# A change to a kernel

A Trainium2 kernel in raw Bass for eight cores. Each change is traced through the code before it is run; then its result is given, and at the end why.

## The inputs

From the reference program:

~~~python
kernel_name = 'mk_sandwich_d1_jaxref_1024_3c224f'
def setup_inputs(seed: int = 0):
    np.random.seed(seed)
    _w = jnp.asarray
    def _L0_attn_setup():
        import jax, jax.numpy as jnp
        import numpy as np
        D_MODEL = 1024
        NUM_HEADS = 16
        D_K = D_MODEL // NUM_HEADS
        key = jax.random.key(seed)
        ks = jax.random.split(key, 9)
        s = 1.0 / np.sqrt(D_MODEL)
        x = jax.random.normal(ks[0], (2, 2048, D_MODEL), dtype=jnp.float32)
        Wq = jax.random.uniform(ks[1], (D_MODEL, D_MODEL), jnp.float32, -s, s)
        bq = jax.random.uniform(ks[2], (D_MODEL,), jnp.float32, -s, s)
        Wk = jax.random.uniform(ks[3], (D_MODEL, D_MODEL), jnp.float32, -s, s)
        bk = jax.random.uniform(ks[4], (D_MODEL,), jnp.float32, -s, s)
        Wv = jax.random.uniform(ks[5], (D_MODEL, D_MODEL), jnp.float32, -s, s)
        bv = jax.random.uniform(ks[6], (D_MODEL,), jnp.float32, -s, s)
        Wo = jax.random.uniform(ks[7], (D_MODEL, D_MODEL), jnp.float32, -s, s)
        bo = jax.random.uniform(ks[8], (D_MODEL,), jnp.float32, -s, s)
        return {'x': x, 'Wq': Wq, 'bq': bq, 'Wk': Wk, 'bk': bk, 'Wv': Wv, 'bv': bv, 'Wo': Wo, 'bo': bo}
    _L0_attn_in = _L0_attn_setup()
    def _L0_ffn_setup():
        import jax, jax.numpy as jnp
        import numpy as np
        DIM = 1024
        HIDDEN = 3072
        SCALE = 1.0 / 127.0
        def _dequant(w_int, dtype):
            return w_int.astype(dtype) * jnp.asarray(SCALE, dtype)
        key = jax.random.key(seed)
        k_x, k_g, k_u, k_d = jax.random.split(key, 4)
        x = jax.random.normal(k_x, (4, 2048, DIM), dtype=jnp.float32)
        w_gate = jax.random.randint(k_g, (HIDDEN, DIM), -127, 128, dtype=jnp.int32)
        w_up = jax.random.randint(k_u, (HIDDEN, DIM), -127, 128, dtype=jnp.int32)
        w_down = jax.random.randint(k_d, (DIM, HIDDEN), -127, 128, dtype=jnp.int32)
        return {'x': x, 'w_gate': w_gate, 'w_up': w_up, 'w_down': w_down}
    _L0_ffn_in = _L0_ffn_setup()
    _d = {
        "L0_attn_x": _L0_attn_in["x"],
        "L0_attn_Wq": _L0_attn_in["Wq"],
        "L0_attn_bq": _L0_attn_in["bq"],
        "L0_attn_Wk": _L0_attn_in["Wk"],
        "L0_attn_bk": _L0_attn_in["bk"],
        "L0_attn_Wv": _L0_attn_in["Wv"],
        "L0_attn_bv": _L0_attn_in["bv"],
        "L0_attn_Wo": _L0_attn_in["Wo"],
        "L0_attn_bo": _L0_attn_in["bo"],
        "L0_ffn_w_gate": _L0_ffn_in["w_gate"],
        "L0_ffn_w_up": _L0_ffn_in["w_up"],
        "L0_ffn_w_down": _L0_ffn_in["w_down"],
    }
    _x0 = _d["L0_attn_x"]
    _d["L0_attn_x"] = jax.random.normal(jax.random.fold_in(jax.random.key(seed), 1), (32, 2048, 1024), dtype=_x0.dtype)
    del _x0
    return _d
~~~

## The kernel

This version passes the check below. Parts that the changes do not touch are left out, as marked.

~~~python
import contextlib
import numpy as np
import concourse.bass as bass
import concourse.mybir as mybir
from concourse.bass_utils import run_bass_kernel_spmd
F32 = mybir.dt.float32
BF16 = mybir.dt.bfloat16
I32 = mybir.dt.int32
AF = mybir.ActivationFunctionType
ALU = mybir.AluOpType
D = 1024
S = 2048
NSEQ = 4
FF = 3072
EPS = 1e-5
QSC = 1.0 / 127.0
NPAIR = 8
NHC = FF // 128
RING = 5
class Sem:
    def __init__(self, name):
        self.name = name
        self.count = 0
        self.handle = None
class Queues:
    def __init__(self):
        self.steps = {k: [] for k in ("sync", "tensor", "vector", "scalar", "gpsimd")}
        self.sems = []
        self.eng = {k: self.sem("q_" + k) for k in ("tensor", "vector", "scalar", "gpsimd")}
    def sem(self, name):
        s = Sem(name)
        self.sems.append(s)
        return s
    def put(self, engine, fn, after, sem=None, amt=1):
        toks = [t for t in after if t is not None]
        self.steps[engine].append((fn, toks, sem, amt))
        if sem is None:
            return None
        sem.count += amt
        return (sem, sem.count)
    def pe(self, fn, after=(), sig=False):
        return self.put("tensor", fn, after, self.eng["tensor"] if sig else None)
    def dve(self, fn, after=()):
        return self.put("vector", fn, after, self.eng["vector"])
    def act(self, fn, after=()):
        return self.put("scalar", fn, after, self.eng["scalar"])
    def pool(self, fn, after=()):
        return self.put("gpsimd", fn, after, self.eng["gpsimd"])
    def dma(self, fn, sem, after=(), engine="sync"):
        return self.put(engine, fn, after, sem, 16)
    def emit(self, nc, es):
        for s in self.sems:
            s.handle = es.enter_context(nc.semaphore(s.name))
        block = es.enter_context(nc.Block())
        def body_of(steps):
            def body(eng):
                held = {}
                for fn, toks, sem, amt in steps:
# ... lines 59 to 63 left out
                    if sem is not None:
                        inst.then_inc(sem.handle, amt)
            return body
        for name, opener in (("sync", block.sync), ("tensor", block.tensor),
# ... lines 68 to 70 left out
class Chunk:
    def __init__(self, go, units=()):
        self.go = go
        self.units = list(units)
def build_program(nseq=NSEQ):
    nblk = 4 * nseq
    nc = bass.Bass("TRN2", target_bir_lowering=False)
    dram = lambda n, shp, d, kind="Internal": nc.dram_tensor(n, shp, d, kind=kind).ap()
    X = dram("x", [nseq * S, D], F32, "ExternalInput")
    OUT = dram("out", [nseq * S, D], F32, "ExternalOutput")
    WSRC = {k: dram("w" + k, [4, 128, 2048], F32, "ExternalInput") for k in "kqvo"}
    WGU = dram("wgu", [NHC, 128, 2048], I32, "ExternalInput")
    WDN = dram("wdn", [128, NHC * D], I32, "ExternalInput")
    BKT = dram("bkt", [128, 8], F32, "ExternalInput")
    BQT = dram("bqt", [128, 8], F32, "ExternalInput")
    BV = dram("bv", [1, D], F32, "ExternalInput")
    BO = dram("bo", [1, D], F32, "ExternalInput")
    WBF = {k: dram("w" + k + "_bf", [4, 128, 2048], BF16) for k in "kqvo"}
    WGUB = dram("wgu_bf", [NHC, 128, 2048], BF16)
    KD = dram("k_d", [nseq * NPAIR, 128, S], BF16)
    VD = dram("v_d", [nseq * NPAIR, 128, 16 * 192], BF16)
    QD = dram("q_d", [nblk * NPAIR, 128, 512], BF16)
    X1D = dram("x1_d", [nseq * S, D], F32)
    es = contextlib.ExitStack()
    sb = lambda n, shp, d: es.enter_context(nc.sbuf_tensor(n, shp, d)).ap()
    wd_t = sb("wd_t", [128, NHC * D], BF16)
    ring = sb("ring", [128, RING * 2048], BF16)
# ... lines 98 to 102 left out
    KVW = 2048 + 512 + 16 * 192
    kv_t = sb("kv_t", [128, 2 * KVW], BF16)
    xin = sb("xin", [128, 2 * D], F32)
    lnb = sb("lnb", [128, 3 * D], BF16)
    xr = sb("xr", [128, 2 * D], F32)
# ... lines 108 to 123 left out
    NST = 6
# ... lines 125 to 128 left out
    ps = es.enter_context(nc.psum_tensor("ps", [128, 4096], F32)).ap()
# ... lines 130 to 139 left out
    q.dve(lambda e: e.memset(vst, 1.0))
    s_b = [q.sem("s_b%d" % i) for i in range(4)]
    t_bk = q.dma(lambda e: e.dma_start(out=bkt, in_=BKT), s_b[0])
    t_bq = q.dma(lambda e: e.dma_start(out=bqt, in_=BQT), s_b[1])
    cast_tok = {}
    def cast(key, dst, src):
        sem = q.sem("c_%s%d" % key)
        cast_tok[key] = q.dma(lambda e: e.dma_start(out=dst, in_=src), sem, engine="gpsimd")
    def cast_w(k, u):
        cast((k, u), WBF[k][u], WSRC[k][u])
    def cast_gu(u):
        cast(("g", u), WGUB[u], WGU[u])
    def cast_wd(u):
        c0, c1 = u * 2048, (u + 1) * 2048
        cast(("d", u), wd_t[:, c0:c1], WDN[:, c0:c1])
    def load_vo_bias():
        a = q.dma(lambda e: e.dma_start(out=bvb, in_=BV.broadcast_to([128, D])), s_b[2],
                  engine="gpsimd")
        b = q.dma(lambda e: e.dma_start(out=bob, in_=BO.broadcast_to([128, D])), s_b[3],
                  engine="gpsimd")
        return a, b
    s_ring = [q.sem("s_ring%d" % i) for i in range(RING)]
    unit_order = []
    unit_uses = {}
    unit_slot = {}
    unit_tok = {}
    slot_free = [None] * RING
    ring_state = {"loaded": 0, "released": 0}
    def load_units():
        while (ring_state["loaded"] < len(unit_order)
               and ring_state["loaded"] - ring_state["released"] < RING):
            k = ring_state["loaded"]
            key = unit_order[k]
            slot = k % RING
            kind, _, u = key
            src = WGUB[u] if kind == "g" else WBF[kind][u]
            unit_slot[key] = slot
            unit_tok[key] = q.dma(
                lambda e, slot=slot, src=src: e.dma_start(
                    out=ring[:, slot * 2048:(slot + 1) * 2048], in_=src),
                s_ring[slot], [slot_free[slot], cast_tok[(kind, u)]])
            ring_state["loaded"] += 1
    def unit_ap(key):
        s0 = unit_slot[key] * 2048
        return ring[:, s0:s0 + 2048]
    def unit_done(key, tok):
        unit_uses[key] -= 1
        if unit_uses[key] == 0:
            slot_free[unit_slot[key]] = tok
            ring_state["released"] += 1
            load_units()
    bank_free = [[] for _ in range(8)]
    fill = {"banks": [6, 7], "i": 0}
    def next_bank():
        b = fill["banks"][fill["i"] % len(fill["banks"])]
        fill["i"] += 1
        return b
    bg = []
    def pump(n):
        for _ in range(n):
            if not bg:
                return
            task = bg.pop(0)
            if next(task["gen"], None) is None:
                task["done"] = True
            else:
                bg.insert(min(1, len(bg)), task)
    def start_task(gen):
        task = {"gen": gen, "done": False}
        bg.append(task)
        return task
    def ensure(task):
        stuck = 0
        while not task["done"]:
            made = next(task["gen"], None)
            if made is None:
                task["done"] = True
                bg.remove(task)
            stuck = 0 if made else stuck + 1
            assert stuck < 4, "a task waits for a tile that is still held"
    st_i = {"n": 0}
    st_free = [None] * NST
    def stats(src, after):
        k = st_i["n"] % NST
        st_i["n"] += 1
        b0 = bst[:, 12 * k:12 * k + 6]
        b1 = bst[:, 12 * k + 6:12 * k + 12]
        ball = bst[:, 12 * k:12 * k + 12].rearrange("p (g x) -> p g x", x=6)
        m2 = mv[:, 2 * k:2 * k + 2]
        q.dve(lambda e: e.bn_stats(b0, src[:, 0:512]), list(after) + [st_free[k]])
        t = q.dve(lambda e: e.bn_stats(b1, src[:, 512:1024]))
        t = q.dve(lambda e: e.bn_aggr(m2, ball), [t])
        return k, t
    def rstd(k, t, scale):
        v = mv[:, 2 * k + 1:2 * k + 2]
        ve = rs[:, 2 * k:2 * k + 1]
        r = rs[:, 2 * k + 1:2 * k + 2]
        t = q.pool(lambda e: e.tensor_scalar(ve, v, scale, EPS, ALU.mult, ALU.add), [t, t_nh])
        return q.pool(lambda e: e.tensor_tensor(r, ve, nhalf, ALU.pow), [t])
# ... lines 239 to 242 left out
    lnb_sets = {1: [0, 1, 2], 3: [1, 2]}
    def lnb_slot(which):
        free = [sl for sl in lnb_sets[which] if not lnb_held[sl]]
        return free[0] if free else None
    def apply_ln(k, t, src, sl):
        lnb_held[sl] = True
        dst = lnb[:, sl * D:(sl + 1) * D]
        t = q.dve(lambda e: e.tensor_scalar(dst, src, mean_of(k), rstd_of(k),
                                            ALU.subtract, ALU.mult), [t, lnb_free[sl]])
        return t
    s_xin = [q.sem("s_xin%d" % i) for i in range(2)]
    xin_free = [None, None]
    ln1_res = {}
    def ln1_task(blk, t4):
        n = 4 * blk + t4
        sl = n % 2
        if t4 >= 2:
            ensure(ln1_tasks[blk][t4 - 2])
        xs = xin[:, sl * D:(sl + 1) * D]
        row = 128 * n
        tl = q.dma(lambda e: e.dma_start(out=xs, in_=X[row:row + 128, :]), s_xin[sl],
                   [xin_free[sl]])
        yield 1
        k, t = stats(xs, [tl])
        t = rstd(k, t, 1.0)
        yield 1
        while lnb_slot(1) is None or (t4 > 0 and not ln1_tasks[blk][t4 - 1]["done"]):
            yield 0
        lsl = lnb_slot(1)
        t = apply_ln(k, t, xs, lsl)
        xin_free[sl] = t
        st_free[k] = t
        ln1_res[(blk, t4)] = (lsl, t)
    fm_free = {}
    def transpose_chunk(get, dst, t4, fm_tok, on_scalar):
        def go():
            lsl, tin = get()
            b = next_bank()
            for c in range(8):
                o = ps_bf[:, 1024 * b + 128 * c:1024 * b + 128 * (c + 1)]
                i = lnb[:, lsl * D + 128 * c:lsl * D + 128 * (c + 1)]
                tp = q.pe(lambda e, o=o, i=i: e.transpose(o, i, ident),
                          [tin, t_id] + bank_free[b] if c == 0 else (), sig=(c == 7))
            lnb_free[lsl] = tp
            lnb_held[lsl] = False
            src = ps_bf[:, 1024 * b:1024 * (b + 1)].rearrange("p (c t) -> p c t", t=128)
            out = dst.rearrange("p (c t) -> p c t", t=512)[:, :, 128 * t4:128 * (t4 + 1)]
            w = [tp] + fm_free.get(id(dst), [])
            if on_scalar:
                te = q.act(lambda e: e.activation(out, src, AF.Copy), w)
            else:
                te = q.dve(lambda e: e.tensor_copy(out, src), w)
            bank_free[b] = [te]
            fm_tok.append(te)
        return Chunk(go)
# ... lines 298 to 304 left out
    ln1_tok = {}
    for blk in range(nblk):
        ln1_tok[blk] = []
# ... lines 308 to 312 left out
    def t1_chunk(blk, t4, tasks):
        def get():
            ensure(tasks[t4])
            return ln1_res[(blk, t4)]
        return transpose_chunk(get, ln1_fm[blk], t4, ln1_tok[blk], True)
    def kq_chunk(kind, blk, oc):
        key = (kind, blk, oc // 2)
        def go():
            b = next_bank()
            w = unit_ap(key)
            fm = ln1_fm[blk]
            for di in range(8):
                o0 = (oc % 2) * 1024 + di * 128
                tp = q.pe(lambda e, o0=o0, di=di: e.matmul(
                    bank(b), w[:, o0:o0 + 128], fm[:, di * 512:(di + 1) * 512],
                    start=(di == 0), stop=(di == 7)),
                    [unit_tok[key]] + ln1_tok[blk] + bank_free[b] if di == 0 else (),
                    sig=(di == 7))
            unit_done(key, tp)
            if kind == "q" and oc == 7:
                fm_free[id(fm)] = [tp]
                if 1 <= blk <= 3:
                    h_gate.append(tp)
            sl = kst_n["n"] % 2
            kst_n["n"] += 1
            dst = kst[:, sl * 512:(sl + 1) * 512]
            bias = (bkt if kind == "k" else bqt)[:, oc:oc + 1]
            te = q.act(lambda e: e.activation(dst, bank(b), AF.Identity, bias=bias),
                       [tp, kst_tok[sl], t_bk, t_bq])
            bank_free[b] = [te]
            s, g = blk // 4, blk % 4
            if kind == "k":
                d = KD[s * NPAIR + oc][:, g * 512:(g + 1) * 512]
            else:
                d = QD[blk * NPAIR + oc]
            kst_tok[sl] = q.dma(lambda e: e.dma_start(out=d, in_=dst), s_kst[sl], [te])
        return Chunk(go, [key])
    def v_chunk(blk, n, t4):
        keys = [("v", blk, 2 * n), ("v", blk, 2 * n + 1)]
        def go():
            b = next_bank()
            fm = ln1_fm[blk]
            for di in range(8):
                w = unit_ap(keys[di // 4])
                d0 = (di % 4) * 512
                tp = q.pe(lambda e, w=w, d0=d0, di=di: e.matmul(
                    bank(b), fm[:, di * 512 + t4 * 128:di * 512 + (t4 + 1) * 128],
                    w[:, d0:d0 + 512], start=(di == 0), stop=(di == 7)),
                    [unit_tok[keys[0]], unit_tok[keys[1]]] + ln1_tok[blk] + bank_free[b]
                    if di == 0 else (), sig=(di == 7))
            unit_done(keys[0], tp)
            unit_done(keys[1], tp)
            sl = vst_n["n"] % 2
            vst_n["n"] += 1
            dst = vst[:, sl * 768:(sl + 1) * 768]
            heads = lambda a: a.rearrange("p (j x c) -> p j x c", x=2, c=64)
            dh = dst.rearrange("p (j x c) -> p j x c", x=3, c=64)[:, :, 0:3:2, :]
            te = q.dve(lambda e: e.tensor_tensor(
                dh, heads(bank(b)), heads(bvb[:, n * 512:(n + 1) * 512]), ALU.add),
                [tp, vst_tok[sl], t_bv[0]])
            bank_free[b] = [te]
            s, kt = blk // 4, 4 * (blk % 4) + t4
            p0 = s * NPAIR + 4 * n
            d = VD[p0:p0 + 4, :, kt * 192:(kt + 1) * 192].rearrange("j p c -> p j c")
            vst_tok[sl] = q.dma(lambda e: e.dma_start(
                out=d, in_=dst.rearrange("p (j c) -> p j c", c=192)), s_vst[sl], [te])
        return Chunk(go, keys)
    def kv_chunks(blk):
        return ([kq_chunk("k", blk, oc) for oc in range(8)]
                + [v_chunk(blk, n, t4) for n in range(2) for t4 in range(4)])
    def q_chunks(blk):
        return [kq_chunk("q", blk, oc) for oc in range(8)]
    s_xr = [q.sem("s_xr%d" % i) for i in range(2)]
    s_x1s = [q.sem("s_x1s%d" % i) for i in range(2)]
    xr_free = [[], []]
    of_free = [None] * 3
    of_task = [None] * 3
    of_slot = {}
    of_n = {"n": 0}
    def of_take(who):
        sl = of_n["n"] % 3
        of_n["n"] += 1
        if of_task[sl] is not None:
            ensure(of_task[sl])
        of_slot[who] = sl
    def of_ap(who):
        sl = of_slot[who]
        return of_t[:, sl * D:(sl + 1) * D]
    x1_stored = {}
    lno_res = {}
    ln3_tok = {}
    o_tok = {}
    mrk_tok = {}
    def lno_task(blk, t4):
        n = 4 * blk + t4
        sl = n % 2
        if t4 >= 2:
            ensure(lno_tasks[(blk, t4 - 2)])
        osl = of_slot[("o", blk, t4)]
        ot = of_ap(("o", blk, t4))
        xs = xr[:, sl * D:(sl + 1) * D]
        row = 128 * n
        mr = mrk[:, n % 16:n % 16 + 1]
        tl = q.dma(lambda e: e.dma_start(out=xs, in_=X[row:row + 128, :]), s_xr[sl],
                   xr_free[sl])
        k, t = stats(ot, o_tok[(blk, t4)])
        t = rstd(k, t, 1.0)
        mrk_tok[(blk, t4)] = q.pool(
            lambda e: e.tensor_tensor(mr, mean_of(k), rstd_of(k), ALU.mult), [t])
        yield 1
        t = q.dve(lambda e: e.scalar_tensor_tensor(xs, ot, rstd_of(k), xs, ALU.mult, ALU.add),
                  [t, tl])
        of_free[osl] = t
        st_free[k] = mrk_tok[(blk, t4)]
        ts = q.dma(lambda e: e.dma_start(out=X1D[row:row + 128, :], in_=xs), s_x1s[sl], [t])
        x1_stored[(blk, t4)] = ts
        yield 1
        k3, t = stats(xs, [t])
        t = rstd(k3, t, 1.0)
        yield 1
        while lnb_slot(3) is None or (t4 > 0 and not lno_tasks[(blk, t4 - 1)]["done"]):
            yield 0
        lsl = lnb_slot(3)
        t = apply_ln(k3, t, xs, lsl)
        st_free[k3] = t
        xr_free[sl] = [ts, t]
        lno_res[(blk, t4)] = (lsl, t)
    lno_tasks = {}
    def o_chunk(blk, t4, n):
        keys = [("o", blk, 2 * n), ("o", blk, 2 * n + 1)]
        def go():
            if t4 == 0 and n == 0:
                for task in norm_tasks[blk]:
                    ensure(task)
            b = next_bank()
            for di in range(8):
                w = unit_ap(keys[di // 4])
                d0 = (di % 4) * 512
                tp = q.pe(lambda e, w=w, d0=d0, di=di: e.matmul(
                    bank(b), attn_t[:, di * 512 + t4 * 128:di * 512 + (t4 + 1) * 128],
                    w[:, d0:d0 + 512], start=(di == 0), stop=(di == 7)),
                    [unit_tok[keys[0]], unit_tok[keys[1]]] + attn_tok[blk] + bank_free[b]
                    if di == 0 else (), sig=(di == 7))
            unit_done(keys[0], tp)
            unit_done(keys[1], tp)
            if t4 == 3 and n == 1:
                attn_free.append(tp)
            who = ("o", blk, t4)
            if n == 0:
                of_take(who)
            dst = of_ap(who)[:, n * 512:(n + 1) * 512]
            te = q.dve(lambda e: e.tensor_tensor(dst, bank(b), bob[:, n * 512:(n + 1) * 512],
                                                 ALU.add), [tp, t_bv[1], of_free[of_slot[who]]])
            bank_free[b] = [te]
            o_tok.setdefault((blk, t4), []).append(te)
            if n == 1:
                lno_tasks[(blk, t4)] = start_task(lno_task(blk, t4))
                of_task[of_slot[who]] = lno_tasks[(blk, t4)]
        return Chunk(go, keys)
    def t3_chunk(blk, t4):
        def get():
            ensure(lno_tasks[(blk, t4)])
            return lno_res[(blk, t4)]
        ln3_tok.setdefault(blk, [])
        return transpose_chunk(get, ln3_t, t4, ln3_tok[blk], False)
# ... lines 478 to 482 left out
    def gu_chunk(blk, hc, which):
        key = ("g", blk, hc)
        def go():
            b = next_bank()
            w = unit_ap(key)
            for di in range(8):
                o0 = which * 1024 + di * 128
                tp = q.pe(lambda e, o0=o0, di=di: e.matmul(
                    bank(b), w[:, o0:o0 + 128], ln3_t[:, di * 512:(di + 1) * 512],
                    start=(di == 0), stop=(di == 7)),
                    [unit_tok[key]] + ln3_tok[blk] + bank_free[b] if di == 0 else (),
                    sig=(di == 7))
            unit_done(key, tp)
            sl = hc % 2
            th = th_t[:, sl * 512:(sl + 1) * 512]
            if which == 0:
                tt = q.act(lambda e: e.activation(th, bank(b), AF.Tanh, scale=0.5 * QSC),
                           [tp, th_free[sl]])
                t1 = q.dve(lambda e: e.scalar_tensor_tensor(
                    t1_t, th, 1.0, bank(b), ALU.add, ALU.mult), [tt, t1_free[0]])
                th_free[sl] = t1
                bank_free[b] = [t1]
                gate["t1"] = t1
            else:
                dst = h_t[:, hc * 512:(hc + 1) * 512]
                te = q.dve(lambda e: e.scalar_tensor_tensor(
                    dst, t1_t, 0.5 * QSC * QSC, bank(b), ALU.mult, ALU.mult),
                    [tp, gate["t1"]] + h_gate + h_free)
                t1_free[0] = te
                bank_free[b] = [te]
                h_tok[blk] = te
                if hc == NHC - 1:
                    fm_free[id(ln3_t)] = [tp]
        return Chunk(go, [key])
    def gu_chunks(blk):
        return [gu_chunk(blk, hc, which) for hc in range(NHC) for which in range(2)]
    s_xf = [q.sem("s_xf%d" % i) for i in range(2)]
# ... lines 520 to 524 left out
    def fin_task(blk, t4):
        n = 4 * blk + t4
        sl = n % 2
        fsl = of_slot[("f", blk, t4)]
        ft = of_ap(("f", blk, t4))
        xs = xf[:, sl * D:(sl + 1) * D]
        row = 128 * n
# ... lines 532 to 538 left out
        tm = q.pool(lambda e: e.tensor_tensor(m, m, r4, ALU.mult), [t])
        tm = q.pool(lambda e: e.tensor_tensor(m, m, mr, ALU.add), [tm, mrk_tok[(blk, t4)]])
        yield 1
        t = q.dve(lambda e: e.scalar_tensor_tensor(xs, ft, r4, xs, ALU.mult, ALU.add),
                  [t, xf_tok[(blk, t4)]])
        of_free[fsl] = t
        yield 1
        t = q.dve(lambda e: e.tensor_scalar(xs, xs, m, None, ALU.subtract), [t, tm])
        st_free[k] = t
        xf_free[sl] = q.dma(lambda e: e.dma_start(out=OUT[row:row + 128, :], in_=xs),
                            s_out[sl], [t])
    def d_chunks(blk, t4):
        state = {}
        def piece(n, third):
            def go():
                sl = (4 * blk + t4) % 2
                if third == 0:
                    state["b"] = next_bank()
                    if n == 0:
                        if (blk, t4 - 2) in fin_tasks:
                            ensure(fin_tasks[(blk, t4 - 2)])
                        of_take(("f", blk, t4))
                        row = 128 * (4 * blk + t4)
                        xs = xf[:, sl * D:(sl + 1) * D]
                        xf_tok[(blk, t4)] = q.dma(
                            lambda e: e.dma_start(out=xs, in_=X1D[row:row + 128, :]),
                            s_xf[sl], [xf_free[sl], x1_stored[(blk, t4)]])
                b = state["b"]
                for hc in range(8 * third, 8 * third + 8):
                    tp = q.pe(lambda e, hc=hc: e.matmul(
                        bank(b), h_t[:, hc * 512 + t4 * 128:hc * 512 + (t4 + 1) * 128],
                        wd_t[:, hc * D + n * 512:hc * D + (n + 1) * 512],
                        start=(hc == 0), stop=(hc == NHC - 1)),
                        [h_tok[blk]] + [cast_tok[("d", i)] for i in range(12)] + bank_free[b]
                        if hc == 0 else (), sig=(hc == NHC - 1))
                if third == 2:
                    if t4 == 3 and n == 1:
                        h_free[:] = [tp]
                    who = ("f", blk, t4)
                    dst = of_ap(who)[:, n * 512:(n + 1) * 512]
                    te = q.act(lambda e: e.activation(dst, bank(b), AF.Copy),
                               [tp, of_free[of_slot[who]]])
                    bank_free[b] = [te]
                    f_tok.setdefault((blk, t4), []).append(te)
                    if n == 1:
                        fin_tasks[(blk, t4)] = start_task(fin_task(blk, t4))
                        of_task[of_slot[who]] = fin_tasks[(blk, t4)]
            return Chunk(go)
        return [piece(n, third) for n in range(2) for third in range(3)]
    s_kv = [q.sem("s_kv%d" % i) for i in range(2)]
    kv_free = [None, None]
    kv_tok = {}
    attn_tok = {}
    attn_free = []
    norm_tasks = {}
    npairs = nblk * NPAIR
    s_tok = [[], []]
    e_free = [None] * 4
    exp_tok = {}
    pv_free = {"a": [], "b": []}
    on_free = [None]
    def kv_load(P):
        if P >= npairs:
            return
        blk, pr = P // NPAIR, P % NPAIR
        sl = P % 2
        base = sl * KVW
        src = (blk // 4) * NPAIR + pr
        w = [kv_free[sl]] + kst_tok + vst_tok
        q.dma(lambda e: e.dma_start(out=kv_t[:, base:base + 2048], in_=KD[src]), s_kv[sl], w)
        q.dma(lambda e: e.dma_start(out=kv_t[:, base + 2048:base + 2560],
                                    in_=QD[blk * NPAIR + pr]), s_kv[sl])
        kv_tok[P] = q.dma(lambda e: e.dma_start(out=kv_t[:, base + 2560:base + KVW],
                                                in_=VD[src]), s_kv[sl])
    def qk_step(i):
        P = i // 8
        base = (P % 2) * KVW
        for j in range(2):
            kt = 2 * (i % 8) + j
            for hd in range(2):
                lo, hi = 64 * hd, 64 * hd + 64
                tp = q.pe(lambda e, lo=lo, hi=hi, kt=kt, j=j, hd=hd: e.matmul(
                    bank(2 * j + hd), kv_t[lo:hi, base + kt * 128:base + (kt + 1) * 128],
                    kv_t[lo:hi, base + 2048:base + 2560], start=True, stop=True),
                    [kv_tok[P]] + s_tok[j] if hd == 0 else (), sig=(hd == 1))
            sl = (2 * i + j) % 4
            te = q.act(lambda e, j=j, sl=sl: e.activation(
                e_t[:, sl * 1024:(sl + 1) * 1024], ps[:, 1024 * j:1024 * (j + 1)],
                AF.Exp, scale=0.125), [tp, e_free[sl]])
            s_tok[j] = [te]
            exp_tok[2 * i + j] = (sl, te)
    def pv_step(i):
        P = i // 8
# ... lines 632 to 650 left out
    def epilogue(P, tp):
        blk, pr = P // NPAIR, P % NPAIR
# ... lines 653 to 664 left out
        def norm():
            yield 1
            for c in range(4):
                d = dn_t[:, c * 128:(c + 1) * 128]
                t = q.dve(lambda e, d=d: e.reciprocal(d, d), [ta, tb])
                yield 1
            t = q.dve(lambda e: e.tensor_tensor(
                attn_t[:, pr * 512:(pr + 1) * 512], on_t, dn_t, ALU.mult), [t] + attn_free)
            on_free[0] = t
            attn_tok.setdefault(blk, []).append(t)
        norm_tasks.setdefault(blk, []).append(start_task(norm()))
    ln1_tasks = {}
    def t1_list(blk):
        ln1_tasks[blk] = [None] * 4
        return [t1_chunk(blk, t4, ln1_tasks[blk]) for t4 in range(4)]
    def interleave(*lists):
        out = []
        for group in lists:
            out += group
        return out
    pro = []
    for blk in range(4):
        pro.append((blk, t1_list(blk) + kv_chunks(blk) + (q_chunks(0) if blk == 0 else [])))
    ngap = 128
    phases = []
    for b in range(nblk):
        dl = [d_chunks(b - 2, t) for t in range(4)] if 2 <= b and b - 2 < nblk - 5 else None
        ol = [[o_chunk(b - 1, t, n) for n in range(2)] for t in range(4)] if b >= 1 else None
        nb = b + 4 if b + 4 < nblk else None
        t1 = t1_list(nb) if nb is not None else []
        front = []
        if dl:
            front += dl[0]
        if ol:
            for t in range(4):
                front += ol[t]
                front += t1[t:t + 1]
                if dl and t in (1, 2):
                    front += dl[1][3 * (t - 1):3 * t]
        else:
            front += t1
        rest = []
        t3 = [t3_chunk(b - 1, t) for t in range(4)] if b >= 1 else []
        rest += t3
        if dl:
            rest += dl[2] + dl[3]
        if b == 0:
            for blk in range(1, 4):
                rest += q_chunks(blk)
        if nb is not None:
            rest += kv_chunks(nb) + q_chunks(nb)
        tail = gu_chunks(b - 1) if b >= 1 else []
        if b >= nblk - 4 and b >= 1:
            for t in range(4):
                tail = tail + d_chunks(b - 1, t)
        place = {}
        def lay(chunks, g0, g1):
            for k, c in enumerate(chunks):
                place.setdefault(g0 + k * (g1 - g0) // len(chunks), []).append(c)
        nt = len(tail)
        nf = len(front)
        lay(front, 0, min(nf, ngap))
        if rest:
            lay(rest, min(nf, ngap - nt - len(rest)), ngap - nt) if ngap - nt > nf else lay(
                rest, nf, nf + len(rest))
        if tail:
            lay(tail, ngap - nt, ngap)
        phases.append((nb, place))
    last = nblk - 1
    post = [o_chunk(last, t, n) for t in range(4) for n in range(2)]
    post += [t3_chunk(last, t) for t in range(4)]
    post += gu_chunks(last)
    for t in range(4):
        post += d_chunks(last, t)
    def note_units(chunks):
        for c in chunks:
            for key in c.units:
                if key not in unit_uses:
                    unit_uses[key] = 0
                    unit_order.append(key)
                unit_uses[key] += 1
    for _, chunks in pro:
        note_units(chunks)
    for _, place in phases:
        for g in sorted(place):
            note_units(place[g])
    note_units(post)
    for u in range(4):
        cast_w("k", u)
    for u in range(4):
        cast_w("v", u)
    t_bv = load_vo_bias()
    for u in range(4):
        cast_w("q", u)
    for u in range(4):
        cast_w("o", u)
    gu_casts = [(cast_gu, u) for u in range(NHC)]
    wd_casts = [(cast_wd, u) for u in range(12)]
    for u in range(8):
        gu_casts[u][0](gu_casts[u][1])
    late_casts = gu_casts[8:] + wd_casts
    fill["banks"] = [6, 7, 4, 5, 0, 1, 2, 3]
    for blk, chunks in pro:
        for t4 in range(4):
            ln1_tasks[blk][t4] = start_task(ln1_task(blk, t4))
        for t4 in range(4):
            chunks[t4].go()
        if blk == 0:
            load_units()
        for c in chunks[4:]:
            c.go()
            pump(1)
    for f, u in late_casts[:16]:
        f(u)
    late_casts = late_casts[16:]
    fill["banks"] = [6, 7]
    lnb_sets[1] = [0]
    pv_free["a"] = list(bank_free[4])
    pv_free["b"] = list(bank_free[5])
    s_tok[0] = bank_free[0] + bank_free[1]
    s_tok[1] = bank_free[2] + bank_free[3]
    kv_load(0)
    kv_load(1)
    qk_step(0)
    for b in range(nblk):
        nb, place = phases[b]
        if nb is not None:
            for t4 in range(4):
                ln1_tasks[nb][t4] = start_task(ln1_task(nb, t4))
        for ss in range(64):
            i = 64 * b + ss
            if i + 1 < 64 * nblk:
                qk_step(i + 1)
            for part in range(2):
                if part == 1:
                    pv_step(i)
                gap = 2 * ss + part
                for c in place.get(gap, []):
                    c.go()
                if late_casts and gap % 4 == 0:
                    f, u = late_casts.pop(0)
                    f(u)
                pump(2)
    fill["banks"] = [6, 7, 0, 1, 2, 3]
    for j in range(2):
        bank_free[2 * j] = list(s_tok[j])
        bank_free[2 * j + 1] = list(s_tok[j])
    for c in post:
        c.go()
        pump(2)
    while bg:
        pump(1)
    q.put("sync", lambda e: e.nop(), [xf_free[0], xf_free[1]])
    q.emit(nc, es)
    es.close()
    return nc
def host_maps(x, Wq, bq, Wk, bk, Wv, bv, Wo, bo, w_gate, w_up, w_down, ncores=8, nseq=NSEQ):
    f = lambda a: np.asarray(a, dtype=np.float32)
# ... lines 823 to 825 left out
    def row_units(w):
        return c(f(w).reshape(2, 4, 128, 2, 512).transpose(3, 0, 2, 1, 4).reshape(4, 128, 2048))
    g = np.asarray(w_gate, dtype=np.int32).reshape(NHC, 128, 8, 128).transpose(0, 3, 2, 1)
    u = np.asarray(w_up, dtype=np.int32).reshape(NHC, 128, 8, 128).transpose(0, 3, 2, 1)
    gu = c(np.stack([g, u], axis=2).reshape(NHC, 128, 2048))
# ... lines 831 to 844 left out
_NC_CACHE = None
def kernel(L0_attn_x, L0_attn_Wq, L0_attn_bq, L0_attn_Wk, L0_attn_bk,
# ... lines 847 to 849 left out
    if _NC_CACHE is None:
        _NC_CACHE = build_program()
# ... lines 852 to 859 left out
~~~

## The check

Each version is built for the chip and then run in the instruction-level simulator with its race detector on. The run must end, and the outputs must be finite and agree with the reference within bounds. A version can fail by a data race, a semaphore race, a deadlock, NaN or inf, wrong values, a read of memory that it has not written, or a refusal by the build. The simulator fills memory that was never written with NaN and refuses most reads of bytes that still belong to an earlier tile.

## Change 1, to the kernel above

~~~diff
--- before.py
+++ after.py
@@ -145,13 +145,30 @@
     def cast(key, dst, src):
         sem = q.sem("c_%s%d" % key)
         cast_tok[key] = q.dma(lambda e: e.dma_start(out=dst, in_=src), sem, engine="gpsimd")
+    res_col = {"k": 0, "v": 4 * 2048, "q": 8 * 2048}
+    res_tok = {}
+    res_done = []
     def cast_w(k, u):
         cast((k, u), WBF[k][u], WSRC[k][u])
+    def cast_resident(k, u):
+        c0 = res_col[k] + u * 2048
+        sem = q.sem("r_%s%d" % (k, u))
+        res_tok[(k, u)] = q.dma(lambda e: e.dma_start(out=wd_t[:, c0:c0 + 2048],
+                                                      in_=WSRC[k][u]), sem, engine="gpsimd")
+    def park(k, u):
+        c0 = res_col[k] + u * 2048
+        sem = q.sem("c_%s%d" % (k, u))
+        cast_tok[(k, u)] = q.dma(lambda e: e.dma_start(out=WBF[k][u],
+                                                       in_=wd_t[:, c0:c0 + 2048]),
+                                 sem, [res_tok[(k, u)]])
     def cast_gu(u):
         cast(("g", u), WGUB[u], WGU[u])
     def cast_wd(u):
         c0, c1 = u * 2048, (u + 1) * 2048
-        cast(("d", u), wd_t[:, c0:c1], WDN[:, c0:c1])
+        sem = q.sem("c_d%d" % u)
+        cast_tok[("d", u)] = q.dma(
+            lambda e: e.dma_start(out=wd_t[:, c0:c1], in_=WDN[:, c0:c1]), sem,
+            res_done + [cast_tok[(k, i)] for k in "kvq" for i in range(4)], engine="gpsimd")
     def load_vo_bias():
         a = q.dma(lambda e: e.dma_start(out=bvb, in_=BV.broadcast_to([128, D])), s_b[2],
                   engine="gpsimd")
@@ -179,10 +196,19 @@
                     out=ring[:, slot * 2048:(slot + 1) * 2048], in_=src),
                 s_ring[slot], [slot_free[slot], cast_tok[(kind, u)]])
             ring_state["loaded"] += 1
+    resident = lambda key: key[0] in res_col and key[1] <= 4
     def unit_ap(key):
+        if resident(key):
+            c0 = res_col[key[0]] + key[2] * 2048
+            return wd_t[:, c0:c0 + 2048]
         s0 = unit_slot[key] * 2048
         return ring[:, s0:s0 + 2048]
+    def unit_ready(key):
+        return res_tok[(key[0], key[2])] if resident(key) else unit_tok[key]
     def unit_done(key, tok):
+        if resident(key):
+            res_done[:] = [tok]
+            return
         unit_uses[key] -= 1
         if unit_uses[key] == 0:
             slot_free[unit_slot[key]] = tok
@@ -208,15 +234,15 @@
         task = {"gen": gen, "done": False}
         bg.append(task)
         return task
+    def advance(task):
+        made = next(task["gen"], None)
+        if made is None:
+            task["done"] = True
+            bg.remove(task)
+        return made != 0
     def ensure(task):
-        stuck = 0
         while not task["done"]:
-            made = next(task["gen"], None)
-            if made is None:
-                task["done"] = True
-                bg.remove(task)
-            stuck = 0 if made else stuck + 1
-            assert stuck < 4, "a task waits for a tile that is still held"
+            assert advance(task), "a task waits for a tile that is still held"
     st_i = {"n": 0}
     st_free = [None] * NST
     def stats(src, after):
@@ -252,18 +278,23 @@
         return t
     s_xin = [q.sem("s_xin%d" % i) for i in range(2)]
     xin_free = [None, None]
+    xin_tok = {}
     ln1_res = {}
+    def xin_load(n):
+        if n >= 4 * nblk:
+            return
+        sl = n % 2
+        row = 128 * n
+        xin_tok[n] = q.dma(lambda e: e.dma_start(out=xin[:, sl * D:(sl + 1) * D],
+                                                 in_=X[row:row + 128, :]), s_xin[sl],
+                           [xin_free[sl]])
     def ln1_task(blk, t4):
         n = 4 * blk + t4
         sl = n % 2
         if t4 >= 2:
             ensure(ln1_tasks[blk][t4 - 2])
         xs = xin[:, sl * D:(sl + 1) * D]
-        row = 128 * n
-        tl = q.dma(lambda e: e.dma_start(out=xs, in_=X[row:row + 128, :]), s_xin[sl],
-                   [xin_free[sl]])
-        yield 1
-        k, t = stats(xs, [tl])
+        k, t = stats(xs, [xin_tok[n]])
         t = rstd(k, t, 1.0)
         yield 1
         while lnb_slot(1) is None or (t4 > 0 and not ln1_tasks[blk][t4 - 1]["done"]):
@@ -273,6 +304,7 @@
         xin_free[sl] = t
         st_free[k] = t
         ln1_res[(blk, t4)] = (lsl, t)
+        xin_load(n + 2)
     fm_free = {}
     def transpose_chunk(get, dst, t4, fm_tok, on_scalar):
         def go():
@@ -326,7 +358,7 @@
                 tp = q.pe(lambda e, o0=o0, di=di: e.matmul(
                     bank(b), w[:, o0:o0 + 128], fm[:, di * 512:(di + 1) * 512],
                     start=(di == 0), stop=(di == 7)),
-                    [unit_tok[key]] + ln1_tok[blk] + bank_free[b] if di == 0 else (),
+                    [unit_ready(key)] + ln1_tok[blk] + bank_free[b] if di == 0 else (),
                     sig=(di == 7))
             unit_done(key, tp)
             if kind == "q" and oc == 7:
@@ -358,7 +390,7 @@
                 tp = q.pe(lambda e, w=w, d0=d0, di=di: e.matmul(
                     bank(b), fm[:, di * 512 + t4 * 128:di * 512 + (t4 + 1) * 128],
                     w[:, d0:d0 + 512], start=(di == 0), stop=(di == 7)),
-                    [unit_tok[keys[0]], unit_tok[keys[1]]] + ln1_tok[blk] + bank_free[b]
+                    [unit_ready(keys[0]), unit_ready(keys[1])] + ln1_tok[blk] + bank_free[b]
                     if di == 0 else (), sig=(di == 7))
             unit_done(keys[0], tp)
             unit_done(keys[1], tp)
@@ -377,23 +409,30 @@
             vst_tok[sl] = q.dma(lambda e: e.dma_start(
                 out=d, in_=dst.rearrange("p (j c) -> p j c", c=192)), s_vst[sl], [te])
         return Chunk(go, keys)
-    def kv_chunks(blk):
-        return ([kq_chunk("k", blk, oc) for oc in range(8)]
-                + [v_chunk(blk, n, t4) for n in range(2) for t4 in range(4)])
+    def v_chunks(blk):
+        return [v_chunk(blk, n, t4) for n in range(2) for t4 in range(4)]
+    def k_chunks(blk):
+        return [kq_chunk("k", blk, oc) for oc in range(8)]
     def q_chunks(blk):
         return [kq_chunk("q", blk, oc) for oc in range(8)]
+    def kvq_chunks(blk):
+        return k_chunks(blk) + v_chunks(blk) + q_chunks(blk)
+    def kv_chunks(blk):
+        return [c for pair in zip(k_chunks(blk), v_chunks(blk)) for c in pair]
     s_xr = [q.sem("s_xr%d" % i) for i in range(2)]
     s_x1s = [q.sem("s_x1s%d" % i) for i in range(2)]
     xr_free = [[], []]
     of_free = [None] * 3
     of_task = [None] * 3
+    of_busy = [False] * 3
     of_slot = {}
     of_n = {"n": 0}
     def of_take(who):
         sl = of_n["n"] % 3
         of_n["n"] += 1
-        if of_task[sl] is not None:
-            ensure(of_task[sl])
+        while of_busy[sl]:
+            assert advance(of_task[sl]), "a norm cannot go on"
+        of_busy[sl] = True
         of_slot[who] = sl
     def of_ap(who):
         sl = of_slot[who]
@@ -403,6 +442,15 @@
     ln3_tok = {}
     o_tok = {}
     mrk_tok = {}
+    xr_tok = {}
+    def xr_load(n):
+        if n >= 4 * nblk:
+            return
+        sl = n % 2
+        row = 128 * n
+        xr_tok[n] = q.dma(lambda e: e.dma_start(out=xr[:, sl * D:(sl + 1) * D],
+                                                in_=X[row:row + 128, :]), s_xr[sl],
+                          xr_free[sl])
     def lno_task(blk, t4):
         n = 4 * blk + t4
         sl = n % 2
@@ -413,8 +461,7 @@
         xs = xr[:, sl * D:(sl + 1) * D]
         row = 128 * n
         mr = mrk[:, n % 16:n % 16 + 1]
-        tl = q.dma(lambda e: e.dma_start(out=xs, in_=X[row:row + 128, :]), s_xr[sl],
-                   xr_free[sl])
+        tl = xr_tok[n]
         k, t = stats(ot, o_tok[(blk, t4)])
         t = rstd(k, t, 1.0)
         mrk_tok[(blk, t4)] = q.pool(
@@ -423,6 +470,7 @@
         t = q.dve(lambda e: e.scalar_tensor_tensor(xs, ot, rstd_of(k), xs, ALU.mult, ALU.add),
                   [t, tl])
         of_free[osl] = t
+        of_busy[osl] = False
         st_free[k] = mrk_tok[(blk, t4)]
         ts = q.dma(lambda e: e.dma_start(out=X1D[row:row + 128, :], in_=xs), s_x1s[sl], [t])
         x1_stored[(blk, t4)] = ts
@@ -437,6 +485,8 @@
         st_free[k3] = t
         xr_free[sl] = [ts, t]
         lno_res[(blk, t4)] = (lsl, t)
+        yield 1
+        xr_load(n + 2)
     lno_tasks = {}
     def o_chunk(blk, t4, n):
         keys = [("o", blk, 2 * n), ("o", blk, 2 * n + 1)]
@@ -451,12 +501,13 @@
                 tp = q.pe(lambda e, w=w, d0=d0, di=di: e.matmul(
                     bank(b), attn_t[:, di * 512 + t4 * 128:di * 512 + (t4 + 1) * 128],
                     w[:, d0:d0 + 512], start=(di == 0), stop=(di == 7)),
-                    [unit_tok[keys[0]], unit_tok[keys[1]]] + attn_tok[blk] + bank_free[b]
+                    [unit_ready(keys[0]), unit_ready(keys[1])] + attn_tok[blk] + bank_free[b]
                     if di == 0 else (), sig=(di == 7))
             unit_done(keys[0], tp)
             unit_done(keys[1], tp)
             if t4 == 3 and n == 1:
-                attn_free.append(tp)
+                attn_free[:] = [tp]
+                o_done.add(blk)
             who = ("o", blk, t4)
             if n == 0:
                 of_take(who)
@@ -490,7 +541,7 @@
                 tp = q.pe(lambda e, o0=o0, di=di: e.matmul(
                     bank(b), w[:, o0:o0 + 128], ln3_t[:, di * 512:(di + 1) * 512],
                     start=(di == 0), stop=(di == 7)),
-                    [unit_tok[key]] + ln3_tok[blk] + bank_free[b] if di == 0 else (),
+                    [unit_ready(key)] + ln3_tok[blk] + bank_free[b] if di == 0 else (),
                     sig=(di == 7))
             unit_done(key, tp)
             sl = hc % 2
@@ -542,6 +593,7 @@
         t = q.dve(lambda e: e.scalar_tensor_tensor(xs, ft, r4, xs, ALU.mult, ALU.add),
                   [t, xf_tok[(blk, t4)]])
         of_free[fsl] = t
+        of_busy[fsl] = False
         yield 1
         t = q.dve(lambda e: e.tensor_scalar(xs, xs, m, None, ALU.subtract), [t, tm])
         st_free[k] = t
@@ -590,6 +642,7 @@
     kv_tok = {}
     attn_tok = {}
     attn_free = []
+    o_done = {-1}
     norm_tasks = {}
     npairs = nblk * NPAIR
     s_tok = [[], []]
@@ -668,6 +721,8 @@
                 d = dn_t[:, c * 128:(c + 1) * 128]
                 t = q.dve(lambda e, d=d: e.reciprocal(d, d), [ta, tb])
                 yield 1
+            while blk - 1 not in o_done:
+                yield 0
             t = q.dve(lambda e: e.tensor_tensor(
                 attn_t[:, pr * 512:(pr + 1) * 512], on_t, dn_t, ALU.mult), [t] + attn_free)
             on_free[0] = t
@@ -677,61 +732,70 @@
     def t1_list(blk):
         ln1_tasks[blk] = [None] * 4
         return [t1_chunk(blk, t4, ln1_tasks[blk]) for t4 in range(4)]
-    def interleave(*lists):
-        out = []
-        for group in lists:
-            out += group
+    def spread(into, extra, lo, hi):
+        out = list(into)
+        for k in reversed(range(len(extra))):
+            out.insert(lo + (k + 1) * (hi - lo) // len(extra), extra[k])
         return out
-    pro = []
-    for blk in range(4):
-        pro.append((blk, t1_list(blk) + kv_chunks(blk) + (q_chunks(0) if blk == 0 else [])))
+    pro = t1_list(0) + kv_chunks(0)
+    for blk in range(1, 4):
+        pro = spread(pro, t1_list(blk), len(pro) - 8, len(pro))
+        if blk == 1:
+            pro += q_chunks(0)
+        pro += kv_chunks(blk)
+    pro_end = q_chunks(1)
     ngap = 128
     phases = []
     for b in range(nblk):
-        dl = [d_chunks(b - 2, t) for t in range(4)] if 2 <= b and b - 2 < nblk - 5 else None
-        ol = [[o_chunk(b - 1, t, n) for n in range(2)] for t in range(4)] if b >= 1 else None
-        nb = b + 4 if b + 4 < nblk else None
-        t1 = t1_list(nb) if nb is not None else []
-        front = []
-        if dl:
-            front += dl[0]
-        if ol:
-            for t in range(4):
-                front += ol[t]
-                front += t1[t:t + 1]
-                if dl and t in (1, 2):
-                    front += dl[1][3 * (t - 1):3 * t]
-        else:
-            front += t1
-        rest = []
-        t3 = [t3_chunk(b - 1, t) for t in range(4)] if b >= 1 else []
-        rest += t3
-        if dl:
-            rest += dl[2] + dl[3]
-        if b == 0:
-            for blk in range(1, 4):
-                rest += q_chunks(blk)
-        if nb is not None:
-            rest += kv_chunks(nb) + q_chunks(nb)
-        tail = gu_chunks(b - 1) if b >= 1 else []
-        if b >= nblk - 4 and b >= 1:
-            for t in range(4):
-                tail = tail + d_chunks(b - 1, t)
+        late = b >= nblk - 4
         place = {}
         def lay(chunks, g0, g1):
             for k, c in enumerate(chunks):
                 place.setdefault(g0 + k * (g1 - g0) // len(chunks), []).append(c)
-        nt = len(tail)
-        nf = len(front)
-        lay(front, 0, min(nf, ngap))
-        if rest:
-            lay(rest, min(nf, ngap - nt - len(rest)), ngap - nt) if ngap - nt > nf else lay(
-                rest, nf, nf + len(rest))
-        if tail:
-            lay(tail, ngap - nt, ngap)
-        phases.append((nb, place))
+        nt1 = b + 5
+        gu = gu_chunks(b - 1) if b >= 1 else []
+        if b == 0:
+            if nblk > 4:
+                lay(t1_list(4), 2, 10)
+                lay(kvq_chunks(4), 10, 80)
+            rest = q_chunks(2) + q_chunks(3)
+            lay(rest, 80, ngap - 4)
+        else:
+            front = []
+            dl = [d_chunks(b - 2, t) for t in range(4)] if b >= 2 else None
+            ol = [[o_chunk(b - 1, t, n) for n in range(2)] for t in range(4)]
+            t3 = [t3_chunk(b - 1, t) for t in range(4)]
+            if dl:
+                front += dl[0]
+            for t in range(4):
+                front += ol[t]
+                if dl and t in (1, 2):
+                    front += dl[1][3 * (t - 1):3 * t]
+            rest = []
+            if dl:
+                rest += dl[2] + dl[3]
+            if b + 4 < nblk:
+                rest += kvq_chunks(b + 4)
+            if rest:
+                rest = spread(rest, t3, 4, len(rest))
+            else:
+                rest = t3
+            nf, ng = len(front), len(gu)
+            g1 = ngap - ng
+            if not late:
+                lay(front, 0, nf)
+                lay(rest, nf, g1)
+                lay(gu, g1, ngap)
+            else:
+                lay(front, 0, nf)
+                lay(rest + gu, nf, ngap)
+        if 5 <= nt1 < nblk:
+            lay(t1_list(nt1), 88, ngap)
+        phases.append(place)
     last = nblk - 1
-    post = [o_chunk(last, t, n) for t in range(4) for n in range(2)]
+    post = []
+    for t in range(4):
+        post += [o_chunk(last, t, n) for n in range(2)] + d_chunks(last - 1, t)
     post += [t3_chunk(last, t) for t in range(4)]
     post += gu_chunks(last)
     for t in range(4):
@@ -739,58 +803,61 @@
     def note_units(chunks):
         for c in chunks:
             for key in c.units:
+                if resident(key):
+                    continue
                 if key not in unit_uses:
                     unit_uses[key] = 0
                     unit_order.append(key)
                 unit_uses[key] += 1
-    for _, chunks in pro:
-        note_units(chunks)
-    for _, place in phases:
+    for place in phases:
         for g in sorted(place):
             note_units(place[g])
     note_units(post)
+    def ln1_start(blk):
+        for t4 in range(4):
+            ln1_tasks[blk][t4] = start_task(ln1_task(blk, t4))
+    fill["banks"] = [6, 7, 4, 5, 0, 1, 2, 3]
+    xin_load(0)
+    xin_load(1)
     for u in range(4):
-        cast_w("k", u)
-    for u in range(4):
-        cast_w("v", u)
+        cast_resident("k", u)
+    ln1_start(0)
+    for t4 in range(2):
+        ensure(ln1_tasks[0][t4])
     t_bv = load_vo_bias()
     for u in range(4):
-        cast_w("q", u)
+        cast_resident("v", u)
+    for t4 in range(2):
+        pro.pop(0).go()
+        ensure(ln1_tasks[0][t4 + 2])
     for u in range(4):
-        cast_w("o", u)
-    gu_casts = [(cast_gu, u) for u in range(NHC)]
-    wd_casts = [(cast_wd, u) for u in range(12)]
-    for u in range(8):
-        gu_casts[u][0](gu_casts[u][1])
-    late_casts = gu_casts[8:] + wd_casts
-    fill["banks"] = [6, 7, 4, 5, 0, 1, 2, 3]
-    for blk, chunks in pro:
-        for t4 in range(4):
-            ln1_tasks[blk][t4] = start_task(ln1_task(blk, t4))
-        for t4 in range(4):
-            chunks[t4].go()
-        if blk == 0:
-            load_units()
-        for c in chunks[4:]:
-            c.go()
-            pump(1)
-    for f, u in late_casts[:16]:
-        f(u)
-    late_casts = late_casts[16:]
+        cast_resident("q", u)
+    for n, c in enumerate(pro):
+        if n in (2, 30, 50):
+            ln1_start(1 + (2, 30, 50).index(n))
+        c.go()
+        pump(1)
+    kv_load(0)
+    kv_load(1)
+    lnb_sets[1] = [0]
+    if nblk > 4:
+        ln1_start(4)
+    for c in pro_end:
+        c.go()
+        pump(1)
+    for k in "kvq":
+        for u in range(4):
+            park(k, u)
+    late_casts = ([(cast_w, ("o", u)) for u in range(4)]
+                  + [(cast_gu, (u,)) for u in range(NHC)] + [(cast_wd, (u,)) for u in range(12)])
     fill["banks"] = [6, 7]
-    lnb_sets[1] = [0]
     pv_free["a"] = list(bank_free[4])
     pv_free["b"] = list(bank_free[5])
     s_tok[0] = bank_free[0] + bank_free[1]
     s_tok[1] = bank_free[2] + bank_free[3]
-    kv_load(0)
-    kv_load(1)
     qk_step(0)
     for b in range(nblk):
-        nb, place = phases[b]
-        if nb is not None:
-            for t4 in range(4):
-                ln1_tasks[nb][t4] = start_task(ln1_task(nb, t4))
+        place = phases[b]
         for ss in range(64):
             i = 64 * b + ss
             if i + 1 < 64 * nblk:
@@ -799,11 +866,17 @@
                 if part == 1:
                     pv_step(i)
                 gap = 2 * ss + part
+                if gap == 76 and 5 <= b + 5 < nblk:
+                    ln1_start(b + 5)
+                if b == 0 and gap == 100:
+                    load_units()
+                    xr_load(0)
+                    xr_load(1)
+                if late_casts and (gap % 6 == 0 if b else gap < 4 or gap % 6 == 0):
+                    f, args = late_casts.pop(0)
+                    f(*args)
                 for c in place.get(gap, []):
                     c.go()
-                if late_casts and gap % 4 == 0:
-                    f, u = late_casts.pop(0)
-                    f(u)
                 pump(2)
     fill["banks"] = [6, 7, 0, 1, 2, 3]
     for j in range(2):
@@ -816,6 +889,7 @@
         pump(1)
     q.put("sync", lambda e: e.nop(), [xf_free[0], xf_free[1]])
     q.emit(nc, es)
+    build_program.left = nc.sbuf_top - nc.sbuf_base
     es.close()
     return nc
 def host_maps(x, Wq, bq, Wk, bk, Wv, bv, Wo, bo, w_gate, w_up, w_down, ncores=8, nseq=NSEQ):
~~~

### Trace

1. The hunks in order.
 - Casts: k/v/q weights go to `wd_t` columns (`res_col` 0, 8192, 16384) on semaphores `r_*`. `park` copies them to `WBF` on `c_*`. `cast_wd` gains waits.
 - `resident`, `unit_ap`, `unit_ready`, `unit_done`: blocks 0..4 of k/v/q bypass the ring.
 - `advance`/`ensure`: any `yield 0` now asserts.
 - `xin_load` and `xr_load`: prefetch two tiles ahead (`s_xin`, `s_xr`).
 - `of_busy`: frees an `of_t` slot earlier in the build.
 - `attn_free` and `o_done`: norms wait for the previous block's last `o_chunk`.
 - `spread`, phases, post: new chunk placement.
 - Start-up: the order of loads, casts, `kv_load` and `ln1_start`.
 - `build_program.left`: a host-side attribute.

2. Size of the resident area. Twelve units of 2048 columns are 24576, and `wd_t` has 24 * 1024 = 24576. The last unit, q3, ends exactly at the edge. The f32-to-bf16 casts are issued from gpsimd, which the Trainium skill (DMA: Bandwidth & Descriptors) requires for a cast; `park` is bf16 to bf16 on sync, which is legal.

3. Does a `cast_wd` overwrite a resident weight still in use? `late_casts` holds 4 + 24 + 12 = 40. Phase 0 pops at gaps 0..3 and at 6, 12, ..., 126: 4 + 21 = 25. Phase 1 pops at 0, 6, 12 for g21..g23, so d0 comes at gap 18 of phase 1. The last resident readers are `q_chunks(2) + q_chunks(3)`, laid from 80 to before 124 in phase 0. `res_done` is read at the call, so it holds the last of those matmul tokens; matmuls complete in program order per the Trainium skill (TensorE: Matmul & The Clock Gate). The parks' reads are covered by `cast_tok[(k, i)] for k in "kvq"`. The last d cast is at gap 84 of phase 1, before the first `d_chunks` in phase 2.

4. Are cast tokens present when the ring asks? `load_units()` first runs at gap 100 of phase 0. The first non-resident units are ("o",0,0..3), then ("k",5,0). The o casts were put at gaps 0..3, and k was parked before phase 0. g units are fetched from gap 51 of phase 1 on; g23 was cast at gap 12. `note_units` skips resident keys and `unit_done` returns early for them, so counts match. Release order follows load order for o (0,1 then 2,3), v and g, so `k % RING` never names a held slot.

5. `xin` prefetch. `xin_load(n + 2)` follows `xin_free[sl] = t`, so the load waits for `apply_ln`. Does `xin_tok[n]` exist for the next block? Prologue: `pro` has 88 chunks, 86 after two pops. Block 1's transposes sit at 12, 15, 18, 21 with its start at 2; block 2's at 40..49 with its start at 30; block 3's at 60..69 with its start at 50. Each start comes after the previous block's four transposes, whose `ensure` completes all its tasks. Block 4 starts after `pro`; later starts are at gap 76, and the preceding `t1_list` ended in the phase before (block 4's at gaps 2..8 of phase 0 itself, before block 5's start). Present every time.

6. `xr` prefetch. `xr_tok[0]` and `xr_tok[1]` are made at gap 100 of phase 0; the first `lno_task` is in phase 1. Task t4=2 first ensures t4=0, whose end issues the load for tile 2. `t3_chunk` ensures all four tasks before the next block. The reload waits for `[ts, t]`, both the store and the norm.

7. The stricter `ensure`. `t1_chunk` with the single slot `[0]`: chunk 0 frees it, then chunk 1's `ensure` finds it free and task 0 done. Could task 3 call `ensure` on a stalled task 1? `pump` rotates only the first two entries, and tasks 1 and 2 are ahead of 3, so task 3 starts after task 1 is done. For lno, tasks 0 and 1 take slots 1 and 2, task 2 stalls, and task 3 ensures task 1, which is not stalled. No assertion arises.

8. `of_t`. A phase takes f0, o0, o1, f1, o2, o3, f2, f3. The fourth take waits for fin0's read of `ft`, and the last for lno2's read of `ot`; `of_busy` clears right after `of_free` is set and before any `yield 0`. A slot is never retaken before its task was started. In post the order o, f, o, f also gives each owner its task before the third take after it.

9. Statistics slots, NST = 6, with norms stalled longer. Steady phase: t3 chunks fall at indices 12, 21, 30, 39 of 40, gaps 38, 51, 65, 78. lno2's second `stats` near gap 16 waits until 38. In between come fin1 and lno3 twice: three. lno3 then waits to 51 with fin2 and fin3 between. In post, lno2 sees fin2 and lno3 twice: three. `st_free` is set before a sixth call.

10. PSUM banks with t3 inserted among d pieces. In steady phases insertion starts at 12, after all 12 pieces. In phases 12..15, `spread(rest, t3, 4, 12)` inserts at 6, 8, 10, 12. Position 8 falls after the second third of an open accumulation. Piece 6 holds bank A, the transpose takes B, piece 8 finishes A; piece 9 takes A, the next transpose B, piece 11 finishes A. Exactly one chunk intervenes each time, so the alternation of two banks keeps them apart. `t1_list` at 88 and beyond meets only gu chunks, which hold no bank open across chunks.

11. Feature-map buffers. `t1_list(b+5)` starts at 88, after `kvq_chunks(b+4)`, whose last q chunk is before 80 and sets `fm_free`. `h_gate` gets tokens for blocks 1..3 before phase 1's gu chunks. gu(b-1) comes after d(b-2), whose last piece sets `h_free`; post has d(14) before gu(15). Down projections cover 0..13 in phases, 14 and 15 in post: all sixteen.

12. `kv_load(0)` and `kv_load(1)` before `q_chunks(1)`. They need K and V of blocks 0..3 and Q of block 0, all in `pro`, and wait on the last tokens of both `kst` and `vst` slots; each slot's earlier store was waited for before reuse. Q of block 1 is emitted before phase 0; q2 and q3 are done in phase 0. K and V of blocks 5..7 end before gap 80 of phases 1..3.

13. `attn_t`. Norm for block b waits in the build until `blk - 1` is in `o_done`; front has 20 chunks, so that is at gap 19, while the first epilogue is expected near gap 15. `attn_free` then names the last reader. Stalled lno tasks at the head of `bg` can starve a norm: norm 1 sits behind fin2 and lno3 until roughly the next epilogue. Is `on_t` then overwritten early? That depends on whether `epilogue` ensures the earlier norm. Those lines are left out, so this stays open as a risk.

14. Deadlock. Every wait names a token already made, and each queue runs in emission order, so no cycle exists. Twelve new semaphores leave the total below the 256 on the core, of which some are reserved. `nc.sbuf_top - nc.sbuf_base` rests on builder attributes that cannot be checked here.

15. Weighing. No printed line yields a fault. The riskiest new access is the int32 cast into `wd_t` over resident weights, closed by `res_done + [cast_tok[(k, i)] ...]` first used at gap 18 of phase 1. The unseen `epilogue` with starved norms is the remaining doubt, and would show as a race. The forecast is a pass.

Verdict before the run: it passes the check (chance of passing: 77 in 100).

### Result

The version passed the check. It also gave the right result on a Trainium2 chip.

## Why change 1 passed

A near version failed with a data race:

~~~text
RaceCondition: Single-core race (core 0)
READ(ring) without proper synchronization with prior op WRITE(ring) that updates s_ring0 to 48, but this READ only waited on s_ring0 >= 32. The prior op is SDMA packets on HWDGE queue of SP (qSPDynamicHW) engines 0,1,2,3,4,5,6,7,8,9,10,11,12,13,14,15 (#216 on engine 0).
Prior Instruction I-485 :  SP DMACopy out=[dt.bfloat16@ring_set:[[10240, 128], [1, 2048]]] in=[dt.bfloat16@wq_bf_set:[[2048, 128], [1, 2048]]] queue=qSPDynamicHW mode=Copy oob_is_err=True cce_op=AluOpType.bypass single_packet=False ant_dge_precooked=True  update:S[s_ring0]+=16
[cut]
~~~

From that version to this one:

~~~diff
--- before.py
+++ after.py
@@ -417,6 +417,5 @@
         return [kq_chunk("q", blk, oc) for oc in range(8)]
     def kvq_chunks(blk):
-        kq, v = k_chunks(blk) + q_chunks(blk), v_chunks(blk)
-        return [c for i in range(8) for c in (kq[2 * i], v[i], kq[2 * i + 1])]
+        return k_chunks(blk) + v_chunks(blk) + q_chunks(blk)
     def kv_chunks(blk):
         return [c for pair in zip(k_chunks(blk), v_chunks(blk)) for c in pair]
@@ -508,5 +507,6 @@
             unit_done(keys[1], tp)
             if t4 == 3 and n == 1:
-                attn_free.append(tp)
+                attn_free[:] = [tp]
+                o_done.add(blk)
             who = ("o", blk, t4)
             if n == 0:
@@ -643,4 +643,5 @@
     attn_tok = {}
     attn_free = []
+    o_done = {-1}
     norm_tasks = {}
     npairs = nblk * NPAIR
@@ -721,4 +722,6 @@
                 t = q.dve(lambda e, d=d: e.reciprocal(d, d), [ta, tb])
                 yield 1
+            while blk - 1 not in o_done:
+                yield 0
             t = q.dve(lambda e: e.tensor_tensor(
                 attn_t[:, pr * 512:(pr + 1) * 512], on_t, dn_t, ALU.mult), [t] + attn_free)
@@ -785,6 +788,6 @@
                 lay(gu, g1, ngap)
             else:
-                every = front + rest + gu
-                lay(every, 0, ngap)
+                lay(front, 0, nf)
+                lay(rest + gu, nf, ngap)
         if 5 <= nt1 < nblk:
             lay(t1_list(nt1), 88, ngap)
@@ -887,4 +890,5 @@
     q.put("sync", lambda e: e.nop(), [xf_free[0], xf_free[1]])
     q.emit(nc, es)
+    build_program.left = nc.sbuf_top - nc.sbuf_base
     es.close()
     return nc
~~~

The place most likely to break is the weight ring. `load_units` picks `slot = k % RING` and gates only on `loaded - released < RING`, a count. This is safe only if units are released in load order.

`return k_chunks(blk) + v_chunks(blk) + q_chunks(blk)` keeps that order: each k or q unit ends after two adjacent chunks, and v units end in pairs.

The near version interleaved `kq[2 * i], v[i], kq[2 * i + 1]`. From phase 1 its unit order was o0..o3, k0, v0, v1, k1, k2, k3, q0 (loads 0 to 10). v0 is load 5, slot 0, `s_ring0` 32. Chunk k3 releases unit k1, the sixth release, while v0 still has two chunks to serve. That admits load 10, q0, into slot 0, with `slot_free[0]` still the token of o0. Its DMA takes `s_ring0` to 48.

The message shows this: a `wq_bf` write to `ring` updating to 48, against a read that waited for 32. The reader's instruction is cut; it is likely a later v chunk's matmul. The rule, release in load order, comes from the code; the message shows the breach.

The `o_done` wait also holds norms back until the earlier block's last `attn_t` reader exists. No printed run isolates it.

The trace in hindsight. The forecast was right. Two supporting statements are false as general claims, without harm to the result. Step 10 says that `t1_list` at 88 and beyond meets only gu chunks, but in phase 0 `t1_list(5)` is laid there among `q_chunks(2) + q_chunks(3)`; those chunks also finish their bank within one chunk, so the conclusion stands. Step 13 gives front 20 chunks, which holds from phase 2 on; in phase 1 it has 8, and the last `o_chunk` is at gap 7. Step 4 decided it: "Release order follows load order for o (0,1 then 2,3), v and g, so `k % RING` never names a held slot". It left k and q unstated, but each of their units serves two adjacent chunks here. Recounts hold: 25 pops in phase 0, d0 at gap 18 and the last at 84 of phase 1, transposes at 12, 15, 18, 21, and t3 at gaps 38, 51, 65, 78. Step 13 rested on the left-out `epilogue` and an estimate of starved norms; the pass shows no such race in this build's schedule. Step 14's semaphore total was an estimate, and its doubt about `build_program.left` is settled by the build succeeding.

To carry over. When chunks that share a ring indexed by load count modulo its size are reordered, list the units in load order and in order of last use, and check that the two agree, because a count of releases does not show which slot is free.
